# A change to a kernel

A Trainium2 kernel in raw Bass. Each change is traced through the code before it is run; then its result is given, and at the end why.

## The inputs

From the reference program:

~~~python
kernel_name = 'mk_early_fusion_embed_d2_tok_img1024_r4_2883b9'
~~~

The reference program's inputs, by name, type and shape:

~~~text
x: float32 [32, 96, 96, 3]
x_txt: int32 [32, 32]
L0_tok_W_proj: float32 [256, 768]
L0_tok_b_proj: float32 [256]
L0_tok_pos_emb: float32 [36, 256]
L0_txt_weights: float32 [1026, 256]
L0_attn_ln_gamma: float32 [256]
L0_attn_ln_beta: float32 [256]
L0_attn_Wq: float32 [32, 32]
L0_attn_bq: float32 [32]
L0_attn_Wk: float32 [32, 32]
L0_attn_bk: float32 [32]
L0_attn_Wv: float32 [32, 32]
L0_attn_bv: float32 [32]
L0_attn_Wp: float32 [32, 32]
L0_attn_u_bias: float32 [8, 32]
L0_attn_v_bias: float32 [8, 32]
L0_attn_Wo: float32 [256, 256]
L0_attn_bo: float32 [256]
L0_ffn_w1: float32 [1024, 256]
L0_ffn_conv_w: float32 [1024, 1, 3]
L0_ffn_conv_b: float32 [1024]
L0_ffn_w2: float32 [256, 1024]
L1_attn_qkv_w: float32 [48, 256]
L1_attn_qkv_b: float32 [48]
L1_attn_proj_w: float32 [256, 256]
L1_attn_proj_b: float32 [256]
L1_ffn_Wr: float32 [8, 256]
L1_ffn_br: float32 [8]
L1_ffn_W1: float32 [8, 1024, 256]
L1_ffn_b1: float32 [8, 1024]
L1_ffn_W2: float32 [8, 256, 1024]
L1_ffn_b2: float32 [8, 256]
~~~

## The kernel

This version passes the check below. Parts that the changes do not touch are left out, as marked.

~~~python
import numpy as np
import concourse.bass as bass
from concourse import mybir
from contextlib import ExitStack
F32 = mybir.dt.float32
BF16 = mybir.dt.bfloat16
I32 = mybir.dt.int32
U32 = mybir.dt.uint32
ALU = mybir.AluOpType
ACT = mybir.ActivationFunctionType
AX = mybir.AxisListType
RED = bass.bass_isa.ReduceOp
P = 128
B, S_IMG, S_TXT = 32, 36, 32
S = S_IMG + S_TXT
NTOK = B * S
D = 256
C = D // P
TILES = NTOK // P
PAIRS = TILES // 2
LN_STEPS = PAIRS + 1
HALF = 6
PARTS = ((0, 2 * HALF), (2 * HALF, TILES))
PATCH = 768
KP = PATCH // P
EG = 4
EGN = B // EG * S_IMG
NTXT = B * S_TXT
TAB = S_TXT + 2
H, DH = 8, 32
HC = H // C
DEEP = 4
LAG = 5
SP1 = S + 1
FF = 1024
FJ = FF // P
GB = 4
GN = GB * S
GROUPS = B // GB
HS = 16
NREP = 16
E = 8
MAX_TILES = (NTOK + E * (P - 1)) // P
ON_POOL = 8
DOWN_AFTER = 4
EPS = 1e-5
MAGIC = 1.5 * 2.0 ** 23
PSUM_W = 512
WE = C * FF + FJ * D
W_EARLY = 4
DIAG_SLOT, RAW_SLOT = 4, 5
LARGEST_AT = 0
INVERT_AT = 5
ROUND_AT = 2
OUT_AT = 7
DOWN_AT = 4
PE_CHUNKS = (0, 2, 3, 4, 6)
PE_BANKS = (2, 3, 2, 3, 2)
UP_BANKS = (0, 1, 6, 7)
AHEAD = 3
TAPS_LAG = 2
SILU_LAG = 2
def wait(e, sem, v):
    if isinstance(v, int) and v <= 0:
        return
    e.wait_ge(sem, v)
def program(nc, a, out):
    ctx = ExitStack()
    with ctx:
        def sb(name, shape, dt=F32):
            return ctx.enter_context(nc.sbuf_tensor(name, shape, dt))
        def sem(name):
            return ctx.enter_context(nc.semaphore(name))
        moe_w = sb("moe_w", [P, E * WE])
        hT_t = sb("hT", [P, C * NTOK])
        yT_t = sb("yT", [P, C * NTOK])
        tm_t = sb("tm", [P, TILES * D])
        hT = hT_t[:, :].rearrange("p (c n) -> p c n", c=C)
# ... lines 79 to 81 left out
            def __init__(self, tensor, at, end):
                self.tensor, self.at, self.end = tensor, at, end
            def take(self, shape, dt=F32, parts=P):
                n = int(np.prod(shape))
                words = n // 2 if dt == BF16 else n
                v = self.tensor[0:parts, self.at:self.at + words]
                self.at += words
                assert self.at <= self.end, (self.at, self.end)
                if dt != F32:
                    v = v.bitcast(dt)
                if len(shape) == 2:
                    v = v.rearrange("p (a b) -> p a b", a=shape[0])
                if len(shape) == 3:
                    v = v.rearrange("p (a b c) -> p a b c", a=shape[0], b=shape[1])
                return v
        def last_experts():
            return Region(moe_w, (E - 2) * WE, E * WE)
        ident = sb("ident", [P, P])
        identb = sb("identb", [P, P], BF16)
        onesf = sb("onesf", [P, P])
# ... lines 102 to 119 left out
        convw = sb("convw", [P, FJ * 3])
        convb = sb("convb", [P, FJ])
        w1m = sb("w1m", [P, 2])
# ... lines 123 to 141 left out
        stage = [sb(f"stage{i}", [P, 2 * D]) for i in range(2)]
# ... lines 143 to 176 left out
        sv = [r.take([FJ, GN]) for _ in range(2)]
        si = r.take([FJ, GN], BF16)
        uu = [r.take([GB, S + 2]) for _ in range(len(UP_BANKS))]
        tt = {j: r.take([GB, S]) for j in range(FJ) if j not in PE_CHUNKS}
        am = [r.take([GN]) for _ in range(2)]
        r = Region(moe_w, DIAG_SLOT * WE, (DIAG_SLOT + 1) * WE)
        diag = r.take([len(PE_CHUNKS), 3, P])
        mr = [r.take([GN]) for _ in range(2)]
        mi = [r.take([GN]) for _ in range(2)]
        fo = [r.take([C, GN]) for _ in range(2)]
        ziT = yT_t[:, 0:NTOK].bitcast(BF16).rearrange("p (c n) -> p c n", c=C)
        rsb = yT_t[:, NTOK:2 * NTOK]
# ... lines 189 to 240 left out
        GATH = 6
        fg = z3
        ps = ctx.enter_context(nc.psum_tensor("ps", [P, 8, PSUM_W], F32))
        scr = [nc.dram_tensor(f"shift{i}", [H, S * SP1], F32, kind="Internal").ap() for i in range(2)]
        xs = nc.dram_tensor("sorted_rows", [MAX_TILES * P, D], F32, kind="Internal").ap()
        ys = nc.dram_tensor("sorted_out", [MAX_TILES * P, D], F32, kind="Internal").ap()
# ... lines 247 to 263 left out
        (ff_pad, ff_diag, ff_cv, ff_mm, ff_u, ff_t1, ff_t2, ff_t3, ff_s, ff_am, ff_red, ff_mr, ff_mi, ff_mul, ff_si, ff_ops,
         ff_fo, ff_fo_free, ff_res) = [sem(n) for n in (
             "ff_pad ff_diag ff_cv ff_mm ff_u ff_t1 ff_t2 ff_t3 ff_s ff_am ff_red ff_mr ff_mi ff_mul ff_si ff_ops "
             "ff_fo ff_fo_free ff_res").split()]
# ... lines 268 to 284 left out
        def tokps(par):
            return ps[:, par, :]
        def zTps(par):
            return ps[:, 2 + par, :]
        def pairs_then_last(e, step, last):
            step(0, 0, 2)
            step(1, 1, 2)
            with e.Fori(1, PAIRS // 2) as i:
                step(2 * i, 0, 2)
                step(2 * i + 1, 1, 2)
            last(PAIRS, 0, 1)
        def on_pe(g, j):
            return g * len(PE_CHUNKS) + sum(c <= j for c in PE_CHUNKS)
        def on_dve(g, j):
            return g * (FJ - len(PE_CHUNKS)) + sum(c <= j for c in range(FJ) if c not in PE_CHUNKS)
        def batches(e, part, order):
            def step(i, q):
                for name, lag in order:
                    b, turn = DEEP * i + q - lag, (DEEP // 2) * i + (q - lag) // 2
                    if not isinstance(b, int) or 0 <= b < B:
                        part[name](b, (q - lag) % DEEP, turn)
            for s in range(2 * DEEP):
                step(s // DEEP, s % DEEP)
            with e.Fori(2, B // DEEP) as i:
                for q in range(DEEP):
                    step(i, q)
            for s in range(B, B + LAG):
                step(s // DEEP, s % DEEP)
# ... lines 313 to 364 left out
            def rows_in(i, par):
                wait(sp, mo_xTps, i - 1)
                sp.dma_start(xt[par], xs[bass.ds(i * P, P), :]).then_inc(mo_xin[par], 16)
# ... lines 368 to 388 left out
        def _(gp):
# ... lines 390 to 411 left out
            def past(gp):
                gp.sem_inc(pool_past, 1)
            def ln_rstd_all(k):
                for part, (lo, hi) in enumerate(PARTS):
                    n = 2 * k + part + 1
                    gp.wait_ge(ln_mv, n)
                    if k == 0:
                        gp.tensor_scalar(ve[:, lo:hi], var[:, lo:hi], 1.0 + EPS, EPS * EPS,
                                         ALU.mult, ALU.add).then_inc(ln_ve, 1)
                    else:
                        gp.tensor_scalar(ve[:, lo:hi], var[:, lo:hi], EPS, None, ALU.add).then_inc(ln_ve, 1)
                    gp.wait_ge(ln_ve, n)
                    gp.tensor_tensor(rstd[:, lo:hi], ve[:, lo:hi], neg_half[:, lo:hi], ALU.pow).then_inc(ln_rstd, 1)
# ... lines 425 to 460 left out
            gp.wait_ge(q_step, 1)
            gp.wait_ge(ln_tokps, 2 * LN_STEPS)
            pairs_then_last(gp, step_diagonal, step_diagonal)
            for u in uu:
                gp.memset(u[:, :, 0:1], 0.0)
                gp.memset(u[:, :, S + 1:S + 2], 0.0).then_inc(ff_pad, 1)
            def quantise(g, par):
                gp.wait_ge(ff_am, g + 1)
                wait(gp, ff_fo, g - 1)
                past(gp)
                gp.partition_all_reduce(mr[par], am[par], P, RED.absmax).then_inc(ff_red, 1)
                gp.wait_ge(ff_red, g + 1)
                past(gp)
                gp.tensor_scalar(mr[par], mr[par], EPS, 1.0 / 127.0, ALU.max, ALU.mult).then_inc(ff_mr, 1)
                if isinstance(g, int) and g == GROUPS - 1:
                    return
                gp.wait_ge(ff_mi, g + 1)
                gp.tensor_tensor(sv[par], sv[par], mi[par].unsqueeze(1).to_broadcast([P, FJ, GN]),
                                 ALU.mult).then_inc(ff_mul, 1)
            def ff_add(g, par):
                gp.wait_ge(ff_fo, g + 1)
                gp.tensor_tensor(hT[:, :, bass.ds(g * GN, GN)], hT[:, :, bass.ds(g * GN, GN)], fo[par],
                                 ALU.add).then_inc(ff_res, 1)
                gp.wait_ge(ff_res, g + 1)
                gp.sem_inc(ff_fo_free, 1)
            gp.sem_inc(ff_fo_free, 2)
            quantise(0, 0)
            def two_groups(i):
                quantise(2 * i + 1, 1)
                ff_add(2 * i, 0)
                quantise(2 * i + 2, 0)
                ff_add(2 * i + 1, 1)
            two_groups(0)
            with gp.Fori(1, GROUPS // 2 - 1) as i:
                two_groups(i)
            quantise(GROUPS - 1, 1)
            ff_add(GROUPS - 2, 0)
            ff_add(GROUPS - 1, 1)
            ln_rstd_all(2)
            ln_rstd_all(3)
            gp.wait_ge(rt_lg, LN_STEPS)
            gp.iota(rev, [[-1, E]], base=E, channel_multiplier=0,
                    allow_small_or_imprecise_dtypes=True).then_inc(rt_c, 1)
# ... lines 504 to 538 left out
        def _(act):
# ... lines 540 to 552 left out
            def evac_tok(k):
                def step(u, par, n):
                    g = k * LN_STEPS + u
                    act.wait_ge(ln_tokps, g + 1)
                    act.activation(tm_t[:, bass.ds(u * 2 * D, n * D)], tokps(par)[:, 0:n * D],
                                   ACT.Copy).then_inc(ln_tok, 1)
                pairs_then_last(act, step, step)
            def evac_zT(k):
                def step(u, par, n):
                    g = k * LN_STEPS + u
                    act.wait_ge(ln_zT, g + 1)
                    w = n * P
                    if k == 0:
                        for c in range(C):
                            ins = act.activation(yT[:, c, bass.ds(u * 2 * P, w)], zTps(par)[:, c * w:(c + 1) * w],
                                                 ACT.Identity, bias=beta[:, c:c + 1], scale=gamma[:, c:c + 1])
                    elif k == 1:
                        src = zTps(par).bitcast(BF16)[:, 0:C * w].rearrange("p (c n) -> p c n", c=C)
                        act.activation(ziT[:, :, bass.ds(u * 2 * P, w)], src, ACT.Copy)
                        act.wait_ge(q_bps, u + 1)
                        ins = act.activation(rsb[:, bass.ds(u * 2 * P, w)], ps[:, 4 + par, 0:w], ACT.Copy,
                                             scale=w1m[:, 0:1])
                    elif k == 2:
                        src = zTps(par)[:, 0:C * w].rearrange("p (c n) -> p c n", c=C)
                        ins = act.activation(yT[:, :, bass.ds(u * 2 * P, w)], src, ACT.Copy)
                    else:
                        wait(act, rt_lgps, u - 1)
                        src = zTps(par)[:, 0:C * w].rearrange("p (c n) -> p c n", c=C)
                        ins = act.activation(zTs[par][:, :, 0:w], src, ACT.Copy)
                    ins.then_inc(ln_out, 1)
                    if k == 3:
                        act.activation(hT_t[:, bass.ds(u * 2 * D, n * D)], z[par][:, 0:n * D],
                                       ACT.Copy).then_inc(z_kept, 1)
                pairs_then_last(act, step, step)
# ... lines 587 to 618 left out
            def tap_mid(g, j):
                act.wait_ge(ff_u, g * FJ + j + 1)
                wait(act, ff_s, (g - 1) * FJ + j + 1)
                act.activation(tt[j], uu[j % 4][:, :, 1:S + 1], ACT.Identity, bias=convb[:, j:j + 1],
                               scale=convw[:, 3 * j + 1:3 * j + 2]).then_inc(ff_t1, 1)
            def silu(g, gpar, j):
                if j == 0:
                    wait(act, ff_si, g - 1)
                dst = sv[gpar]
                if j in PE_CHUNKS:
                    act.wait_ge(ff_cv, on_pe(g, j))
                    src = ps[:, PE_BANKS[PE_CHUNKS.index(j)], 0:GN]
                    act.activation(dst[:, j], src, ACT.Silu, bias=convb[:, j:j + 1]).then_inc(ff_s, 1)
                else:
                    act.wait_ge(ff_t3, on_dve(g, j))
                    act.activation(dst[:, j].rearrange("p (b s) -> p b s", b=GB), tt[j],
                                   ACT.Silu).then_inc(ff_s, 1)
            def ff_group(g, gpar):
                for j in range(FJ + SILU_LAG):
                    if j < FJ and j not in PE_CHUNKS:
                        tap_mid(g, j)
                    if j >= SILU_LAG:
                        silu(g, gpar, j - SILU_LAG)
            act.wait_ge(ld_ff, 32)
            ff_group(0, 0)
            ff_group(1, 1)
            with act.Fori(1, GROUPS // 2) as i:
                ff_group(2 * i, 0)
                ff_group(2 * i + 1, 1)
            evac_tok(2)
            evac_zT(2)
            def evac_q7(g, par):
                act.wait_ge(a1_qps, g + 1)
                wait(act, a1_wps, g - 1)
                act.activation(q7[par], ps[0:HS, 0, 0:GN], ACT.Identity, bias=bq1[:, 0:1]).then_inc(a1_q, 1)
# ... lines 654 to 702 left out
        def _(dve):
            n = [0]
            def step(ins):
                n[0] += 1
                ins.then_inc(txt_step, 1)
            def after_step():
                dve.wait_ge(txt_step, n[0])
# ... lines 710 to 768 left out
            def stage_in(k, u, par, n):
                g = k * LN_STEPS + u
                wait(dve, ln_tokps, g - 1)
                dve.tensor_copy(stage[par][:, 0:n * D].rearrange("p (c n) -> p c n", c=C),
                                hT[:, :, bass.ds(u * 2 * P, n * P)]).then_inc(ln_staged, 1)
            def stats(k, u, par, n):
                g = k * LN_STEPS + u
                dve.wait_ge(ln_tok, g + 1)
                for m in range(n):
                    ins = dve.bn_stats(bn[:, bass.ds((2 * u + m) * 6, 6)],
                                       tm_t[:, bass.ds((2 * u + m) * D, D)])
                ins.then_inc(ln_bn, 1)
            def moments(k, part):
                lo, hi = PARTS[part]
                b, m = bnv[:, lo:hi], bsum[:, :, lo:hi]
                n = 2 * (2 * k + part)
                dve.wait_ge(ln_bn, k * LN_STEPS + (HALF, LN_STEPS)[part])
                dve.tensor_tensor(m[:, 0], b[:, :, 2], b[:, :, 5], ALU.add)
                dve.tensor_tensor(m[:, 1], b[:, :, 1], b[:, :, 4], ALU.subtract)
                dve.tensor_tensor(m[:, 2], b[:, :, 1], b[:, :, 4], ALU.add).then_inc(ln_ba, 1)
                dve.wait_ge(ln_ba, n + 1)
                dve.scalar_tensor_tensor(m[:, 3], m[:, 1], 0.25, m[:, 1], ALU.mult, ALU.mult)
                dve.tensor_scalar(mean[:, lo:hi], m[:, 2], 0.5, None, ALU.mult).then_inc(ln_ba, 1)
                dve.wait_ge(ln_ba, n + 2)
                dve.scalar_tensor_tensor(var[:, lo:hi], m[:, 0], 1.0 / D, m[:, 3], ALU.mult,
                                         ALU.add).then_inc(ln_mv, 1)
# ... lines 795 to 811 left out
                def step(u, par, n):
                    g = k * LN_STEPS + u
                    wait(dve, ln_zT, g - 1)
                    if k == 3:
                        wait(dve, z_kept, u - 1)
                    for m in range(n):
                        t = 2 * u + m
                        dst = z[par][:, m * D:(m + 1) * D]
                        ins = dve.tensor_scalar(dst, tm_t[:, bass.ds(t * D, D)], mean[:, bass.ds(t, 1)],
                                                rstd[:, bass.ds(t, 1)], ALU.subtract, ALU.mult)
                    ins.then_inc(ln_z, 1)
# ... lines 823 to 902 left out
            def quant_step(u, par, n):
# ... lines 904 to 911 left out
                dve.tensor_scalar(zb[par][:, 0:n * D], tm_t[:, bass.ds(u * 2 * D, n * D)], -MAGIC, None,
                                  ALU.add).then_inc(ln_z, 1)
            dve.wait_ge(ln_tokps, 2 * LN_STEPS)
            pairs_then_last(dve, quant_step, quant_step)
            def dequant(g, j):
                dve.wait_ge(ff_mm, g * FJ + j + 1)
                bg, bj = (g, j - 4) if j >= 4 else (g - 1, j - 4 + FJ)
                if bj in PE_CHUNKS:
                    wait(dve, ff_cv, on_pe(bg, bj))
                else:
                    wait(dve, ff_t3, on_dve(bg, bj))
                dve.tensor_tensor(uu[j % 4][:, :, 1:S + 1], ps[:, UP_BANKS[j % 4], 0:GN].rearrange("p (b s) -> p b s", b=GB),
                                  rsb[:, bass.ds(g * GN, GN)].rearrange("p (b s) -> p b s", b=GB),
                                  ALU.mult).then_inc(ff_u, 1)
            def taps(g, j):
                n = on_dve(g, j)
                dve.wait_ge(ff_t1, n)
                dve.scalar_tensor_tensor(tt[j], uu[j % 4][:, :, 0:S], convw[:, 3 * j:3 * j + 1], tt[j],
                                         ALU.mult, ALU.add).then_inc(ff_t2, 1)
                dve.wait_ge(ff_t2, n)
                dve.scalar_tensor_tensor(tt[j], uu[j % 4][:, :, 2:S + 2], convw[:, 3 * j + 2:3 * j + 3], tt[j],
                                         ALU.mult, ALU.add).then_inc(ff_t3, 1)
            def largest(g, gpar):
                dve.wait_ge(ff_s, (g + 1) * FJ)
                dve.tensor_reduce(am[gpar], sv[gpar].rearrange("p j n -> p n j"), AX.X, ALU.max,
                                  apply_absolute_value=True).then_inc(ff_am, 1)
            def invert(g, gpar):
                dve.wait_ge(ff_mr, g + 1)
                dve.reciprocal(mi[gpar], mr[gpar]).then_inc(ff_mi, 1)
            def round_si(g, gpar):
                dve.wait_ge(ff_mul, g + 1)
                wait(dve, ff_ops, g)
                dve.tensor_scalar(si, sv[gpar], MAGIC, -MAGIC, ALU.add, ALU.add).then_inc(ff_si, 1)
            def ff_out(g, gpar):
                dve.wait_ge(ff_ops, g + 1)
                wait(dve, ff_fo_free, g + 1)
                for c in range(C):
                    ins = dve.scalar_tensor_tensor(fo[gpar][:, c], ps[:, 4 + c, 0:GN], w1m[:, 1:2], mr[gpar],
                                                   ALU.mult, ALU.mult)
                ins.then_inc(ff_fo, 1)
            def ff_group(g, gpar):
                for j in range(FJ + TAPS_LAG):
                    if j < FJ:
                        dequant(g, j)
                    if TAPS_LAG <= j and j - TAPS_LAG not in PE_CHUNKS:
                        taps(g, j - TAPS_LAG)
                    if j == ROUND_AT and (not isinstance(g, int) or g > 1):
                        round_si(g - 2, gpar)
                    if j == LARGEST_AT and (not isinstance(g, int) or g > 0):
                        largest(g - 1, 1 - gpar)
                    if j == OUT_AT and (not isinstance(g, int) or g > 1):
                        ff_out(g - 2, gpar)
                    if j == INVERT_AT and (not isinstance(g, int) or g > 0):
                        invert(g - 1, 1 - gpar)
            dve.wait_ge(ln_out, 2 * LN_STEPS)
            dve.wait_ge(ff_pad, len(UP_BANKS))
            for g in range(4):
                ff_group(g, g % 2)
            with dve.Fori(2, GROUPS // 2) as i:
                ff_group(2 * i, 0)
                ff_group(2 * i + 1, 1)
            def pair_in(*us):
                for u in us:
                    stage_in(2, u, u % 2, 2 if u < PAIRS else 1)
            def pair_stats(*us):
                for u in us:
                    stats(2, u, u % 2, 2 if u < PAIRS else 1)
            round_si(GROUPS - 2, 0)
            largest(GROUPS - 1, 1)
            dve.wait_ge(ff_res, GROUPS - 2)
            pair_in(0, 1)
            ff_out(GROUPS - 2, 0)
            pair_in(2)
            pair_stats(0)
            pair_in(3)
            pair_stats(1)
            invert(GROUPS - 1, 1)
            dve.wait_ge(ff_mi, GROUPS)
            dve.tensor_tensor(sv[1], sv[1], mi[1].unsqueeze(1).to_broadcast([P, FJ, GN]),
                              ALU.mult).then_inc(ff_mul, 1)
            round_si(GROUPS - 1, 1)
# ... lines 993 to 996 left out
            dve.wait_ge(ld_pj, 16)
            dve.tensor_reduce(pj[:, :], pj_raw, AX.X, ALU.add).then_inc(pj_done, 1)
            dve.wait_ge(ff_res, GROUPS - 1)
            pair_in(6)
            pair_stats(4)
            ff_out(GROUPS - 1, 1)
            pair_stats(5, 6)
            moments(2, 0)
            dve.wait_ge(ff_res, GROUPS)
# ... lines 1006 to 1009 left out
            def y_group(g, par):
                dve.tensor_copy(y7[par], yT[:, :, bass.ds(g * GN, GN)]).then_inc(a1_y, 1)
# ... lines 1012 to 1138 left out
        def _(pe):
# ... lines 1140 to 1158 left out
            def to_tokens(k):
                def step(u, par, n):
                    g = k * LN_STEPS + u
                    pe.wait_ge(ln_staged, g + 1)
                    wait(pe, ln_tok, g - 1)
                    for m in range(n):
                        for c in range(C):
                            ins = pe.transpose(tokps(par)[:, m * D + c * P:m * D + (c + 1) * P],
                                               stage[par][:, c * n * P + m * P:c * n * P + (m + 1) * P],
                                               ident[:, :])
                    ins.then_inc(ln_tokps, 1)
                if k != 2:
                    pairs_then_last(pe, step, step)
                else:
                    for u in range(DOWN_AFTER):
                        step(u, u % 2, 2)
                    down(GROUPS - 1)
                    for u in range(DOWN_AFTER, LN_STEPS):
                        step(u, u % 2, 2 if u < PAIRS else 1)
            def to_features(k):
                def step(u, par, n):
                    g = k * LN_STEPS + u
                    pe.wait_ge(ln_z, g + 1)
                    wait(pe, ln_out, g - 1)
                    for c in range(C):
                        for m in range(n):
                            lo = c * n * P + m * P
                            if k == 1:
                                ins = pe.transpose(zTps(par).bitcast(BF16)[:, lo:lo + P],
                                                   zb[par][:, m * D + c * P:m * D + (c + 1) * P], identb[:, :])
                            else:
                                ins = pe.transpose(zTps(par)[:, lo:lo + P],
                                                   z[par][:, m * D + c * P:m * D + (c + 1) * P], ident[:, :])
                    ins.then_inc(ln_zT, 1)
                    if k == 1:
                        pe.wait_ge(q_diag, u + 1)
                        pe.matmul(ps[:, 4 + par, 0:n * P], onesf[:, :], stage[par][:, 0:n * P],
                                  start=True, stop=True).then_inc(q_bps, 1)
                pairs_then_last(pe, step, step)
# ... lines 1198 to 1268 left out
            def up(g, j):
                wait(pe, ff_u, g * FJ + j - 3)
                for c in range(C):
                    ins = pe.matmul(ps[:, UP_BANKS[j % 4], 0:GN], w1v[:, c, j * P:(j + 1) * P],
                                    ziT[:, c, bass.ds(g * GN, GN)], start=(c == 0), stop=(c == C - 1))
                ins.then_inc(ff_mm, 1)
            def convolve(g, j):
                n = PE_CHUNKS.index(j)
                pe.wait_ge(ff_u, g * FJ + j + 1)
                last = [c for c, b in zip(PE_CHUNKS, PE_BANKS) if b == PE_BANKS[n]]
                m = last.index(j)
                bg, bj = (g, last[m - 1]) if m > 0 else (g - 1, last[-1])
                wait(pe, ff_s, bg * FJ + bj + 1)
                for k in range(3):
                    ins = pe.matmul(ps[:, PE_BANKS[n], 0:GN], diag[:, n, k], uu[j % 4][:, :, k:k + S],
                                    start=(k == 0), stop=(k == 2))
                ins.then_inc(ff_cv, 1)
            def down(g):
                pe.wait_ge(ff_si, g + 1)
                wait(pe, ff_fo, g)
                for c in range(C):
                    for j in range(FJ):
                        ins = pe.matmul(ps[:, 4 + c, 0:GN], w2v[:, j, c * P:(c + 1) * P], si[:, j],
                                        start=(j == 0), stop=(j == FJ - 1))
                ins.then_inc(ff_ops, 1)
            def ff_group(g):
                for j in range(AHEAD):
                    up(g, j)
                for j in range(FJ):
                    if j + AHEAD < FJ:
                        up(g, j + AHEAD)
                    if j in PE_CHUNKS:
                        convolve(g, j)
                    if j == DOWN_AT and (not isinstance(g, int) or g > 1):
                        down(g - 2)
            pe.wait_ge(ln_out, 2 * LN_STEPS)
            pe.wait_ge(wq_done, 2)
            pe.wait_ge(ff_diag, 1)
            for g in range(3):
                ff_group(g)
            with pe.Fori(3, GROUPS) as g:
                ff_group(g)
            down(GROUPS - 2)
            to_tokens(2)
            to_features(2)
            def q_of7(g, par):
                pe.wait_ge(a1_y, g + 1)
                wait(pe, a1_q, g)
                for c in range(C):
                    ins = pe.matmul(ps[0:HS, 0, 0:GN], wqkv_v[:, c, 0:HS], y7[par][:, c],
                                    start=(c == 0), stop=(c == C - 1))
                ins.then_inc(a1_qps, 1)
# ... lines 1321 to 1479 left out
def lay_out(i):
    def cols(v):
        return v.reshape(-1, P).T
    def feat(w):
        return w.T.reshape(-1, P, w.shape[0]).transpose(1, 0, 2)
# ... lines 1485 to 1489 left out
    def every(v):
        return np.broadcast_to(v.reshape(1, -1), (P, v.size))
# ... lines 1492 to 1507 left out
    return {
# ... lines 1509 to 1518 left out
        "bq": np.tile(i["L0_attn_bq"], HC).reshape(P, 1),
        "bk": np.tile(i["L0_attn_bk"], HC).reshape(P, 1),
        "bv": np.tile(i["L0_attn_bv"], HC).reshape(P, 1),
# ... lines 1522 to 1540 left out
def kernel(**inputs):
# ... lines 1542 to 1546 left out
    for name, v in lay_out({k: _np.asarray(v) for k, v in inputs.items()}).items():
        v = _np.ascontiguousarray(v)
        arrays[f"in_{name}"] = v
        args[name] = nc.dram_tensor(f"in_{name}", v.shape, mybir.dt.from_np(v.dtype), kind="ExternalInput").ap()
    out = nc.dram_tensor("out_rows", (NTOK, D), F32, kind="ExternalOutput").ap()
# ... lines 1552 to 1555 left out
~~~

## The check

Each version is built for the chip and then run in the instruction-level simulator with its race detector on. The run must end, and the outputs must be finite and agree with the reference within bounds. A version can fail by a data race, a semaphore race, a deadlock, NaN or inf, wrong values, a read of memory that it has not written, or a refusal by the build. The simulator fills memory that was never written with NaN and refuses most reads of bytes that still belong to an earlier tile.

## Change 1, to the kernel above

~~~diff
--- before.py
+++ after.py
@@ -42,24 +42,20 @@
 E = 8
 MAX_TILES = (NTOK + E * (P - 1)) // P
 ON_POOL = 8
-DOWN_AFTER = 4
 EPS = 1e-5
 MAGIC = 1.5 * 2.0 ** 23
 PSUM_W = 512
 WE = C * FF + FJ * D
 W_EARLY = 4
 DIAG_SLOT, RAW_SLOT = 4, 5
-LARGEST_AT = 0
-INVERT_AT = 5
-ROUND_AT = 2
-OUT_AT = 7
-DOWN_AT = 4
-PE_CHUNKS = (0, 2, 3, 4, 6)
-PE_BANKS = (2, 3, 2, 3, 2)
-UP_BANKS = (0, 1, 6, 7)
-AHEAD = 3
-TAPS_LAG = 2
-SILU_LAG = 2
+JP = FJ // 2
+NPAIR = GROUPS * JP
+PE_CHUNKS = (0, 2, 4, 5, 6, 7)
+DVE_CHUNKS = (1, 3)
+UP_BANKS = (0, 6)
+CONV_BANKS = (2, 3)
+SCALE_BANK = 4
+DOWN_BANK = 5
 def wait(e, sem, v):
     if isinstance(v, int) and v <= 0:
         return
@@ -176,13 +172,22 @@
         r = last_experts()
         sv = [r.take([FJ, GN]) for _ in range(2)]
         si = r.take([FJ, GN], BF16)
-        uu = [r.take([GB, S + 2]) for _ in range(len(UP_BANKS))]
-        tt = {j: r.take([GB, S]) for j in range(FJ) if j not in PE_CHUNKS}
+        tt = {j: r.take([GB, S]) for j in DVE_CHUNKS}
+        mt = r.take([2, GN])
         am = [r.take([GN]) for _ in range(2)]
+        mrs = r.take([GN])
+        dgi = r.take([GB, S], parts=S)
+        dgs = r.take([GB, S], parts=S)
+        tk_max = r.take([GB], parts=S)
+        tk_s = r.take([GB], parts=S)
+        tk_inv = r.take([GB], parts=S)
+        tk_out = r.take([GB], parts=S)
+        r = Region(tm_t, TILES * D - JP * 2 * GB * (S + 2), TILES * D)
+        uu = [r.take([2, GB, S + 2]) for _ in range(JP)]
+        r = Region(tm_t, 0, TILES * D // 2)
+        av = [r.take([2, GN]) for _ in range(2)]
         r = Region(moe_w, DIAG_SLOT * WE, (DIAG_SLOT + 1) * WE)
         diag = r.take([len(PE_CHUNKS), 3, P])
-        mr = [r.take([GN]) for _ in range(2)]
-        mi = [r.take([GN]) for _ in range(2)]
         fo = [r.take([C, GN]) for _ in range(2)]
         ziT = yT_t[:, 0:NTOK].bitcast(BF16).rearrange("p (c n) -> p c n", c=C)
         rsb = yT_t[:, NTOK:2 * NTOK]
@@ -261,10 +266,9 @@
              sem(n) for n in (
                  "at_bias at_pbps at_pbd at_y at_qkps at_qkv at_vps at_v at_posps at_posp at_cps at_s at_mx "
                  "at_sub at_p at_pTps at_pT at_ctxps at_rz at_ctx at_ctxTps at_ctxT at_wops at_res at_ones").split()]
-        (ff_pad, ff_diag, ff_cv, ff_mm, ff_u, ff_t1, ff_t2, ff_t3, ff_s, ff_am, ff_red, ff_mr, ff_mi, ff_mul, ff_si, ff_ops,
-         ff_fo, ff_fo_free, ff_res) = [sem(n) for n in (
-             "ff_pad ff_diag ff_cv ff_mm ff_u ff_t1 ff_t2 ff_t3 ff_s ff_am ff_red ff_mr ff_mi ff_mul ff_si ff_ops "
-             "ff_fo ff_fo_free ff_res").split()]
+        (ff_pad, ff_diag, ff_cv, ff_mm, ff_u, ff_t1, ff_t2, ff_s, ff_av, ff_mx, ff_tps, ff_scale, ff_dgs, ff_ips, ff_sps, ff_mr, ff_mul, ff_si, ff_ops, ff_fo, ff_res) = [sem(n) for n in (
+             "ff_pad ff_diag ff_cv ff_mm ff_u ff_t1 ff_t2 ff_s ff_av ff_mx ff_tps ff_scale "
+             "ff_dgs ff_ips ff_sps ff_mr ff_mul ff_si ff_ops ff_fo ff_res").split()]
         (a1_y, a1_qps, a1_kps, a1_q, a1_k, a1_vps, a1_v, a1_wps, a1_w, a1_ops, a1_o, a1_pps, a1_res) = [
             sem(n) for n in (
                 "a1_y a1_qps a1_kps a1_q a1_k a1_vps a1_v a1_wps a1_w a1_ops a1_o a1_pps a1_res").split()]
@@ -296,7 +300,7 @@
         def on_pe(g, j):
             return g * len(PE_CHUNKS) + sum(c <= j for c in PE_CHUNKS)
         def on_dve(g, j):
-            return g * (FJ - len(PE_CHUNKS)) + sum(c <= j for c in range(FJ) if c not in PE_CHUNKS)
+            return g * len(DVE_CHUNKS) + sum(c <= j for c in DVE_CHUNKS)
         def batches(e, part, order):
             def step(i, q):
                 for name, lag in order:
@@ -461,41 +465,24 @@
             gp.wait_ge(q_step, 1)
             gp.wait_ge(ln_tokps, 2 * LN_STEPS)
             pairs_then_last(gp, step_diagonal, step_diagonal)
+            gp.wait_ge(ln_z, 2 * LN_STEPS)
             for u in uu:
-                gp.memset(u[:, :, 0:1], 0.0)
-                gp.memset(u[:, :, S + 1:S + 2], 0.0).then_inc(ff_pad, 1)
-            def quantise(g, par):
-                gp.wait_ge(ff_am, g + 1)
-                wait(gp, ff_fo, g - 1)
-                past(gp)
-                gp.partition_all_reduce(mr[par], am[par], P, RED.absmax).then_inc(ff_red, 1)
-                gp.wait_ge(ff_red, g + 1)
-                past(gp)
-                gp.tensor_scalar(mr[par], mr[par], EPS, 1.0 / 127.0, ALU.max, ALU.mult).then_inc(ff_mr, 1)
-                if isinstance(g, int) and g == GROUPS - 1:
-                    return
-                gp.wait_ge(ff_mi, g + 1)
-                gp.tensor_tensor(sv[par], sv[par], mi[par].unsqueeze(1).to_broadcast([P, FJ, GN]),
-                                 ALU.mult).then_inc(ff_mul, 1)
-            def ff_add(g, par):
-                gp.wait_ge(ff_fo, g + 1)
-                gp.tensor_tensor(hT[:, :, bass.ds(g * GN, GN)], hT[:, :, bass.ds(g * GN, GN)], fo[par],
-                                 ALU.add).then_inc(ff_res, 1)
-                gp.wait_ge(ff_res, g + 1)
-                gp.sem_inc(ff_fo_free, 1)
-            gp.sem_inc(ff_fo_free, 2)
-            quantise(0, 0)
-            def two_groups(i):
-                quantise(2 * i + 1, 1)
-                ff_add(2 * i, 0)
-                quantise(2 * i + 2, 0)
-                ff_add(2 * i + 1, 1)
-            two_groups(0)
-            with gp.Fori(1, GROUPS // 2 - 1) as i:
-                two_groups(i)
-            quantise(GROUPS - 1, 1)
-            ff_add(GROUPS - 2, 0)
-            ff_add(GROUPS - 1, 1)
+                gp.memset(u[:, :, :, 0:1], 0.0)
+                gp.memset(u[:, :, :, S + 1:S + 2], 0.0).then_inc(ff_pad, 1)
+            def scale_diagonal(g):
+                gp.wait_ge(ff_scale, 5 * g + 4)
+                wait(gp, ff_sps, g)
+                gp.tensor_tensor(dgs, ident[0:S, 0:S].unsqueeze(1).to_broadcast([S, GB, S]),
+                                 tk_out.unsqueeze(2).to_broadcast([S, GB, S]), ALU.mult).then_inc(ff_dgs, 1)
+            def ff_add(g):
+                gp.wait_ge(ff_fo, 2 * g + 2)
+                at = slice(g * GN, (g + 1) * GN)
+                gp.tensor_tensor(hT[:, :, at], hT[:, :, at], fo[g % 2], ALU.add).then_inc(ff_res, 1)
+            for g in range(GROUPS + 1):
+                if g < GROUPS:
+                    scale_diagonal(g)
+                if g > 0:
+                    ff_add(g - 1)
             ln_rstd_all(2)
             ln_rstd_all(3)
             gp.wait_ge(rt_lg, LN_STEPS)
@@ -617,35 +604,52 @@
             evac_tok(1)
             evac_zT(1)
             def tap_mid(g, j):
-                act.wait_ge(ff_u, g * FJ + j + 1)
+                act.wait_ge(ff_u, JP * g + j // 2 + 1)
                 wait(act, ff_s, (g - 1) * FJ + j + 1)
-                act.activation(tt[j], uu[j % 4][:, :, 1:S + 1], ACT.Identity, bias=convb[:, j:j + 1],
+                act.activation(tt[j], uu[j // 2][:, j % 2, :, 1:S + 1], ACT.Identity, bias=convb[:, j:j + 1],
                                scale=convw[:, 3 * j + 1:3 * j + 2]).then_inc(ff_t1, 1)
-            def silu(g, gpar, j):
+            def silu(g, j):
                 if j == 0:
                     wait(act, ff_si, g - 1)
-                dst = sv[gpar]
+                dst = sv[g % 2]
                 if j in PE_CHUNKS:
                     act.wait_ge(ff_cv, on_pe(g, j))
-                    src = ps[:, PE_BANKS[PE_CHUNKS.index(j)], 0:GN]
+                    src = ps[:, CONV_BANKS[(on_pe(g, j) - 1) % 2], 0:GN]
                     act.activation(dst[:, j], src, ACT.Silu, bias=convb[:, j:j + 1]).then_inc(ff_s, 1)
                 else:
-                    act.wait_ge(ff_t3, on_dve(g, j))
+                    act.wait_ge(ff_t2, 2 * on_dve(g, j))
                     act.activation(dst[:, j].rearrange("p (b s) -> p b s", b=GB), tt[j],
                                    ACT.Silu).then_inc(ff_s, 1)
-            def ff_group(g, gpar):
-                for j in range(FJ + SILU_LAG):
-                    if j < FJ and j not in PE_CHUNKS:
-                        tap_mid(g, j)
-                    if j >= SILU_LAG:
-                        silu(g, gpar, j - SILU_LAG)
+            def magnitude(g, k):
+                act.wait_ge(ff_s, g * FJ + 2 * k + 2)
+                wait(act, ff_mx, 4 * g + 1 if k > 1 else 4 * g - 2 + k)
+                act.activation(av[k % 2], sv[g % 2][:, 2 * k:2 * k + 2], ACT.Abs).then_inc(ff_av, 1)
+            def out_scale(g):
+                act.wait_ge(ff_sps, g + 1)
+                wait(act, ff_fo, 2 * g)
+                act.activation(mrs, ps[:, SCALE_BANK, 0:GN], ACT.Copy).then_inc(ff_mr, 1)
             act.wait_ge(ld_ff, 32)
-            ff_group(0, 0)
-            ff_group(1, 1)
-            with act.Fori(1, GROUPS // 2) as i:
-                ff_group(2 * i, 0)
-                ff_group(2 * i + 1, 1)
-            evac_tok(2)
+            for g in range(GROUPS):
+                tap_mid(g, 1)
+                silu(g, 0)
+                if g > 1:
+                    out_scale(g - 2)
+                tap_mid(g, 3)
+                for j in range(1, FJ):
+                    silu(g, j)
+                    if j % 2 == 1:
+                        magnitude(g, j // 2)
+            out_scale(GROUPS - 2)
+            def tok_step(u):
+                act.wait_ge(ln_tokps, 2 * LN_STEPS + u + 1)
+                n = 2 if u < PAIRS else 1
+                act.activation(tm_t[:, u * 2 * D:(u * 2 + n) * D], tokps(u % 2)[:, 0:n * D],
+                               ACT.Copy).then_inc(ln_tok, 1)
+            for u in range(4):
+                tok_step(u)
+            out_scale(GROUPS - 1)
+            for u in range(4, LN_STEPS):
+                tok_step(u)
             evac_zT(2)
             def evac_q7(g, par):
                 act.wait_ge(a1_qps, g + 1)
@@ -913,96 +917,120 @@
                                   ALU.add).then_inc(ln_z, 1)
             dve.wait_ge(ln_tokps, 2 * LN_STEPS)
             pairs_then_last(dve, quant_step, quant_step)
-            def dequant(g, j):
-                dve.wait_ge(ff_mm, g * FJ + j + 1)
-                bg, bj = (g, j - 4) if j >= 4 else (g - 1, j - 4 + FJ)
-                if bj in PE_CHUNKS:
-                    wait(dve, ff_cv, on_pe(bg, bj))
-                else:
-                    wait(dve, ff_t3, on_dve(bg, bj))
-                dve.tensor_tensor(uu[j % 4][:, :, 1:S + 1], ps[:, UP_BANKS[j % 4], 0:GN].rearrange("p (b s) -> p b s", b=GB),
-                                  rsb[:, bass.ds(g * GN, GN)].rearrange("p (b s) -> p b s", b=GB),
-                                  ALU.mult).then_inc(ff_u, 1)
+            def dequant(n):
+                g, p = n // JP, n % JP
+                dve.wait_ge(ff_mm, n + 1)
+                if g > 0:
+                    wait(dve, ff_cv, on_pe(g - 1, 2 * p + 1))
+                    wait(dve, ff_t2, 2 * on_dve(g - 1, 2 * p + 1))
+                b = UP_BANKS[n % 2]
+                dve.tensor_tensor(uu[p][:, :, :, 1:S + 1],
+                                  ps[:, b:b + 2, 0:GN].rearrange("p j (b s) -> p j b s", b=GB),
+                                  rsb[:, g * GN:(g + 1) * GN].rearrange("p (b s) -> p b s", b=GB)
+                                  .unsqueeze(1).to_broadcast([P, 2, GB, S]), ALU.mult).then_inc(ff_u, 1)
             def taps(g, j):
                 n = on_dve(g, j)
+                u = uu[j // 2][:, j % 2]
                 dve.wait_ge(ff_t1, n)
-                dve.scalar_tensor_tensor(tt[j], uu[j % 4][:, :, 0:S], convw[:, 3 * j:3 * j + 1], tt[j],
+                dve.scalar_tensor_tensor(tt[j], u[:, :, 0:S], convw[:, 3 * j:3 * j + 1], tt[j],
                                          ALU.mult, ALU.add).then_inc(ff_t2, 1)
-                dve.wait_ge(ff_t2, n)
-                dve.scalar_tensor_tensor(tt[j], uu[j % 4][:, :, 2:S + 2], convw[:, 3 * j + 2:3 * j + 3], tt[j],
-                                         ALU.mult, ALU.add).then_inc(ff_t3, 1)
-            def largest(g, gpar):
-                dve.wait_ge(ff_s, (g + 1) * FJ)
-                dve.tensor_reduce(am[gpar], sv[gpar].rearrange("p j n -> p n j"), AX.X, ALU.max,
-                                  apply_absolute_value=True).then_inc(ff_am, 1)
-            def invert(g, gpar):
+                dve.wait_ge(ff_t2, 2 * n - 1)
+                dve.scalar_tensor_tensor(tt[j], u[:, :, 2:S + 2], convw[:, 3 * j + 2:3 * j + 3], tt[j],
+                                         ALU.mult, ALU.add).then_inc(ff_t2, 1)
+            def larger(g, k):
+                dve.wait_ge(ff_av, JP * g + k + 1)
+                wait(dve, ff_mx, 4 * g + k - 1)
+                dve.tensor_tensor(mt, av[0] if k == 1 else mt, av[k % 2], ALU.max).then_inc(ff_mx, 1)
+            def largest(g):
+                dve.wait_ge(ff_mx, 4 * g + 3)
+                wait(dve, ff_tps, g - 1)
+                dve.tensor_tensor(am[g % 2], mt[:, 0], mt[:, 1], ALU.max).then_inc(ff_mx, 1)
+            def token_scales(g):
+                dve.wait_ge(ff_tps, g + 1)
+                dve.tensor_reduce(tk_max, ps[0:S, SCALE_BANK, 0:GB * P].rearrange("p (b k) -> p b k", b=GB),
+                                  AX.X, ALU.max).then_inc(ff_scale, 1)
+                dve.wait_ge(ff_scale, 5 * g + 1)
+                dve.tensor_scalar(tk_s, tk_max, EPS, 1.0 / 127.0, ALU.max, ALU.mult).then_inc(ff_scale, 1)
+                dve.wait_ge(ff_scale, 5 * g + 2)
+                dve.reciprocal(tk_inv, tk_s).then_inc(ff_scale, 1)
+                wait(dve, ff_dgs, g)
+                dve.tensor_scalar(tk_out, tk_s, w1m[0:S, 1:2], None, ALU.mult).then_inc(ff_scale, 1)
+                dve.wait_ge(ff_scale, 5 * g + 3)
+                wait(dve, ff_ips, g)
+                dve.tensor_tensor(dgi, ident[0:S, 0:S].unsqueeze(1).to_broadcast([S, GB, S]),
+                                  tk_inv.unsqueeze(2).to_broadcast([S, GB, S]), ALU.mult).then_inc(ff_scale, 1)
+            def scale_up(g, half):
+                dve.wait_ge(ff_ips, g + 1)
+                x = sv[g % 2][:, half * JP:(half + 1) * JP]
+                dve.tensor_tensor(x, x, ps[:, SCALE_BANK, 0:GN].unsqueeze(1).to_broadcast([P, JP, GN]),
+                                  ALU.mult).then_inc(ff_mul, 1)
+            def round_si(g):
+                dve.wait_ge(ff_mul, 2 * g + 2)
+                wait(dve, ff_ops, 2 * g)
+                dve.tensor_scalar(si, sv[g % 2], MAGIC, -MAGIC, ALU.add, ALU.add).then_inc(ff_si, 1)
+            def ff_out_half(g, c):
+                dve.wait_ge(ff_ops, 2 * g + c + 1)
                 dve.wait_ge(ff_mr, g + 1)
-                dve.reciprocal(mi[gpar], mr[gpar]).then_inc(ff_mi, 1)
-            def round_si(g, gpar):
-                dve.wait_ge(ff_mul, g + 1)
-                wait(dve, ff_ops, g)
-                dve.tensor_scalar(si, sv[gpar], MAGIC, -MAGIC, ALU.add, ALU.add).then_inc(ff_si, 1)
-            def ff_out(g, gpar):
-                dve.wait_ge(ff_ops, g + 1)
-                wait(dve, ff_fo_free, g + 1)
-                for c in range(C):
-                    ins = dve.scalar_tensor_tensor(fo[gpar][:, c], ps[:, 4 + c, 0:GN], w1m[:, 1:2], mr[gpar],
-                                                   ALU.mult, ALU.mult)
-                ins.then_inc(ff_fo, 1)
-            def ff_group(g, gpar):
-                for j in range(FJ + TAPS_LAG):
-                    if j < FJ:
-                        dequant(g, j)
-                    if TAPS_LAG <= j and j - TAPS_LAG not in PE_CHUNKS:
-                        taps(g, j - TAPS_LAG)
-                    if j == ROUND_AT and (not isinstance(g, int) or g > 1):
-                        round_si(g - 2, gpar)
-                    if j == LARGEST_AT and (not isinstance(g, int) or g > 0):
-                        largest(g - 1, 1 - gpar)
-                    if j == OUT_AT and (not isinstance(g, int) or g > 1):
-                        ff_out(g - 2, gpar)
-                    if j == INVERT_AT and (not isinstance(g, int) or g > 0):
-                        invert(g - 1, 1 - gpar)
-            dve.wait_ge(ln_out, 2 * LN_STEPS)
-            dve.wait_ge(ff_pad, len(UP_BANKS))
-            for g in range(4):
-                ff_group(g, g % 2)
-            with dve.Fori(2, GROUPS // 2) as i:
-                ff_group(2 * i, 0)
-                ff_group(2 * i + 1, 1)
+                wait(dve, ff_res, g - 1)
+                dve.tensor_tensor(fo[g % 2][:, c], ps[:, DOWN_BANK, 0:GN], mrs, ALU.mult).then_inc(ff_fo, 1)
             def pair_in(*us):
                 for u in us:
+                    dve.wait_ge(ff_res, min(u + 1, GROUPS))
                     stage_in(2, u, u % 2, 2 if u < PAIRS else 1)
             def pair_stats(*us):
                 for u in us:
                     stats(2, u, u % 2, 2 if u < PAIRS else 1)
-            round_si(GROUPS - 2, 0)
-            largest(GROUPS - 1, 1)
-            dve.wait_ge(ff_res, GROUPS - 2)
+            dve.wait_ge(ln_out, 2 * LN_STEPS)
+            dve.wait_ge(ff_pad, JP)
+            dequant(0)
+            for g in range(GROUPS):
+                dequant(JP * g + 1)
+                if g > 0:
+                    larger(g - 1, 3)
+                    largest(g - 1)
+                taps(g, 1)
+                dequant(JP * g + 2)
+                if g > 0:
+                    token_scales(g - 1)
+                taps(g, 3)
+                if g > 1:
+                    ff_out_half(g - 2, 0)
+                dequant(JP * g + 3)
+                larger(g, 1)
+                if g > 1:
+                    ff_out_half(g - 2, 1)
+                if g > 0:
+                    scale_up(g - 1, 0)
+                if g + 1 < GROUPS:
+                    dequant(JP * g + 4)
+                larger(g, 2)
+                if g > 0:
+                    scale_up(g - 1, 1)
+                    round_si(g - 1)
+            larger(GROUPS - 1, 3)
+            largest(GROUPS - 1)
             pair_in(0, 1)
-            ff_out(GROUPS - 2, 0)
+            token_scales(GROUPS - 1)
+            ff_out_half(GROUPS - 2, 0)
             pair_in(2)
+            ff_out_half(GROUPS - 2, 1)
+            scale_up(GROUPS - 1, 0)
+            scale_up(GROUPS - 1, 1)
+            round_si(GROUPS - 1)
             pair_stats(0)
             pair_in(3)
             pair_stats(1)
-            invert(GROUPS - 1, 1)
-            dve.wait_ge(ff_mi, GROUPS)
-            dve.tensor_tensor(sv[1], sv[1], mi[1].unsqueeze(1).to_broadcast([P, FJ, GN]),
-                              ALU.mult).then_inc(ff_mul, 1)
-            round_si(GROUPS - 1, 1)
             pair_in(4)
             pair_stats(2)
             pair_in(5)
             pair_stats(3)
+            ff_out_half(GROUPS - 1, 0)
+            ff_out_half(GROUPS - 1, 1)
             dve.wait_ge(ld_pj, 16)
             dve.tensor_reduce(pj[:, :], pj_raw, AX.X, ALU.add).then_inc(pj_done, 1)
-            dve.wait_ge(ff_res, GROUPS - 1)
             pair_in(6)
-            pair_stats(4)
-            ff_out(GROUPS - 1, 1)
-            pair_stats(5, 6)
+            pair_stats(4, 5, 6)
             moments(2, 0)
-            dve.wait_ge(ff_res, GROUPS)
             pair_in(7, 8)
             pair_stats(7, 8)
             moments(2, 1)
@@ -1167,14 +1195,7 @@
                                                stage[par][:, c * n * P + m * P:c * n * P + (m + 1) * P],
                                                ident[:, :])
                     ins.then_inc(ln_tokps, 1)
-                if k != 2:
-                    pairs_then_last(pe, step, step)
-                else:
-                    for u in range(DOWN_AFTER):
-                        step(u, u % 2, 2)
-                    down(GROUPS - 1)
-                    for u in range(DOWN_AFTER, LN_STEPS):
-                        step(u, u % 2, 2 if u < PAIRS else 1)
+                pairs_then_last(pe, step, step)
             def to_features(k):
                 def step(u, par, n):
                     g = k * LN_STEPS + u
@@ -1266,50 +1287,91 @@
             to_features(1)
             w1v = w1i.rearrange("p (c f) -> p c f", c=C)
             w2v = w2i.rearrange("p (j d) -> p j d", j=FJ)
-            def up(g, j):
-                wait(pe, ff_u, g * FJ + j - 3)
-                for c in range(C):
-                    ins = pe.matmul(ps[:, UP_BANKS[j % 4], 0:GN], w1v[:, c, j * P:(j + 1) * P],
-                                    ziT[:, c, bass.ds(g * GN, GN)], start=(c == 0), stop=(c == C - 1))
+            def up(n):
+                g, p = n // JP, n % JP
+                wait(pe, ff_u, n - 1)
+                for m in range(2):
+                    j = 2 * p + m
+                    for c in range(C):
+                        ins = pe.matmul(ps[:, UP_BANKS[n % 2] + m, 0:GN], w1v[:, c, j * P:(j + 1) * P],
+                                        ziT[:, c, g * GN:(g + 1) * GN], start=(c == 0), stop=(c == C - 1))
                 ins.then_inc(ff_mm, 1)
             def convolve(g, j):
-                n = PE_CHUNKS.index(j)
-                pe.wait_ge(ff_u, g * FJ + j + 1)
-                last = [c for c, b in zip(PE_CHUNKS, PE_BANKS) if b == PE_BANKS[n]]
-                m = last.index(j)
-                bg, bj = (g, last[m - 1]) if m > 0 else (g - 1, last[-1])
-                wait(pe, ff_s, bg * FJ + bj + 1)
+                n = on_pe(g, j) - 1
+                pe.wait_ge(ff_u, JP * g + j // 2 + 1)
+                if n > 1:
+                    before = PE_CHUNKS[(n - 2) % len(PE_CHUNKS)]
+                    wait(pe, ff_s, (n - 2) // len(PE_CHUNKS) * FJ + before + 1)
                 for k in range(3):
-                    ins = pe.matmul(ps[:, PE_BANKS[n], 0:GN], diag[:, n, k], uu[j % 4][:, :, k:k + S],
-                                    start=(k == 0), stop=(k == 2))
+                    ins = pe.matmul(ps[:, CONV_BANKS[n % 2], 0:GN], diag[:, PE_CHUNKS.index(j), k],
+                                    uu[j // 2][:, j % 2, :, k:k + S], start=(k == 0), stop=(k == 2))
                 ins.then_inc(ff_cv, 1)
-            def down(g):
+            def largest_T(g):
+                pe.wait_ge(ff_mx, 4 * g + 4)
+                wait(pe, ff_mr, g)
+                for b in range(GB):
+                    ins = pe.transpose(ps[0:S, SCALE_BANK, b * P:(b + 1) * P], am[g % 2][:, b * S:(b + 1) * S],
+                                       ident[:, :])
+                ins.then_inc(ff_tps, 1)
+            def spread_inverse(g):
+                pe.wait_ge(ff_scale, 5 * g + 5)
+                pe.matmul(ps[:, SCALE_BANK, 0:GN], onesf[0:S, :], dgi.rearrange("p b s -> p (b s)"),
+                          start=True, stop=True).then_inc(ff_ips, 1)
+            def spread_scale(g):
+                pe.wait_ge(ff_mul, 2 * g + 2)
+                pe.wait_ge(ff_dgs, g + 1)
+                pe.matmul(ps[:, SCALE_BANK, 0:GN], onesf[0:S, :], dgs.rearrange("p b s -> p (b s)"),
+                          start=True, stop=True).then_inc(ff_sps, 1)
+            def down(g, c):
                 pe.wait_ge(ff_si, g + 1)
-                wait(pe, ff_fo, g)
-                for c in range(C):
-                    for j in range(FJ):
-                        ins = pe.matmul(ps[:, 4 + c, 0:GN], w2v[:, j, c * P:(c + 1) * P], si[:, j],
-                                        start=(j == 0), stop=(j == FJ - 1))
+                wait(pe, ff_fo, 2 * g + c)
+                for j in range(FJ):
+                    ins = pe.matmul(ps[:, DOWN_BANK, 0:GN], w2v[:, j, c * P:(c + 1) * P], si[:, j],
+                                    start=(j == 0), stop=(j == FJ - 1))
                 ins.then_inc(ff_ops, 1)
-            def ff_group(g):
-                for j in range(AHEAD):
-                    up(g, j)
-                for j in range(FJ):
-                    if j + AHEAD < FJ:
-                        up(g, j + AHEAD)
-                    if j in PE_CHUNKS:
-                        convolve(g, j)
-                    if j == DOWN_AT and (not isinstance(g, int) or g > 1):
-                        down(g - 2)
+            def tokens2(*us):
+                for u in us:
+                    pe.wait_ge(ln_staged, 2 * LN_STEPS + u + 1)
+                    wait(pe, ln_tok, 2 * LN_STEPS + u - 1)
+                    n = 2 if u < PAIRS else 1
+                    for m in range(n):
+                        for c in range(C):
+                            ins = pe.transpose(tokps(u % 2)[:, m * D + c * P:m * D + (c + 1) * P],
+                                               stage[u % 2][:, c * n * P + m * P:c * n * P + (m + 1) * P],
+                                               ident[:, :])
+                    ins.then_inc(ln_tokps, 1)
             pe.wait_ge(ln_out, 2 * LN_STEPS)
             pe.wait_ge(wq_done, 2)
             pe.wait_ge(ff_diag, 1)
-            for g in range(3):
-                ff_group(g)
-            with pe.Fori(3, GROUPS) as g:
-                ff_group(g)
-            down(GROUPS - 2)
-            to_tokens(2)
+            up(0)
+            up(1)
+            for g in range(GROUPS):
+                for p in range(JP):
+                    if p == 0 and g > 1:
+                        spread_scale(g - 2)
+                    if p == 1 and g > 0:
+                        largest_T(g - 1)
+                    if p == 2 and g > 0:
+                        spread_inverse(g - 1)
+                    for j in (2 * p, 2 * p + 1):
+                        if j in PE_CHUNKS:
+                            convolve(g, j)
+                    if JP * g + p + 2 < NPAIR:
+                        up(JP * g + p + 2)
+                    if p < C and g > 1:
+                        down(g - 2, p)
+            spread_scale(GROUPS - 2)
+            down(GROUPS - 2, 0)
+            tokens2(0, 1)
+            largest_T(GROUPS - 1)
+            down(GROUPS - 2, 1)
+            spread_inverse(GROUPS - 1)
+            tokens2(2, 3)
+            spread_scale(GROUPS - 1)
+            down(GROUPS - 1, 0)
+            tokens2(4, 5)
+            down(GROUPS - 1, 1)
+            tokens2(6, 7, 8)
             to_features(2)
             def q_of7(g, par):
                 pe.wait_ge(a1_y, g + 1)
~~~

### Trace

**Step 1. Hunks in order.**
- Constants: pairs of chunks (JP=4, NPAIR=32), PE_CHUNKS (0,2,4,5,6,7), DVE_CHUNKS (1,3), banks up 0/1 and 6/7, conv 2/3, scale 4, down 5.
- Buffers: uu and av move into tm_t; mt, mrs, dgi, dgs and tk_* join the last-expert region; mr and mi leave; diag grows.
- Semaphores: ff_t3, ff_am, ff_red, ff_mi, ff_fo_free go; ff_av, ff_mx, ff_tps, ff_scale, ff_dgs, ff_ips, ff_sps come. ff_ops and ff_fo now count twice per group.
- Pool: the all-reduce and multiply go; scale_diagonal comes; `ff_add` is unrolled.
- ACT: tap_mid, silu, magnitude, out_scale, tok_step.
- DVE: dequant by pairs, larger/largest, token_scales, scale_up, half outputs, new tail.
- PE: up by pairs, convolve on alternating banks, largest_T, two spreads, down by halves, tokens2.

**Step 2. Space and aliasing.** GROUPS=8, GN=272, TILES=17, LN_STEPS=9. tm_t has 4352 words. uu takes 4·2·4·70=2240, at 2112..4352; av takes 1088, at 0..1088. The last-expert region has 8192: sv 4352, si 1088, tt 544, mt 544, am 544, mrs 272, dgi 272, dgs 272, tk 16, total 7904. Slot 4: 2304+1088=3392 of 4096. All fit.

Could uu's pads overwrite tm_t while the quantiser reads it? `gp.wait_ge(ln_z, 2 * LN_STEPS)` is 18, the last quant_step. DVE waits ff_pad 4, so every dequant, and through it every av write, comes later.

Could tok_step overwrite live data? Steps 0..3 write 0..2048, over av only. Largest(7) has waited ff_mx 31, so larger(7,3) has finished before stage_in. tok_step(4) reaches 2048..2560, over uu; its ln_tokps follows all convolutions on PE, whose matmuls complete in program order, and taps(7,·) ended before silu(7,3). Ordered.

**Step 3. Up, dequant, taps, convolve.** up(n) waits ff_u n-1, the dequant of n-2, which used the same bank pair. dequant(0) waits ff_mm 1. dequant(13) is g=3, p=1: ff_cv on_pe(2,3)=14, and ff_t2 2·on_dve(2,3)=12, so chunks 2 and 3 of group 2 have been consumed. dequant(31) asks ff_cv on_pe(6,7)=42. tap_mid's read is covered through ff_t1 and taps.

taps counts n=2g+1 and 2g+2; its increments are 2n-1 and 2n, and silu waits 2n. The operands have three free dims ([2,4,68]), one of the two inputs from PSUM, across two banks; the Trainium skill's advanced details allow a multi-bank read in one instruction.

convolve: n=2 (g0, chunk 4) waits ff_s 1 (silu 0). n=6 (g1, chunk 0) waits ff_s 7 (silu 6). n=47 waits ff_s 7·8+5+1=62, chunk 5 being n=45. silu uses the same parity. Bank reuse is closed.

**Step 4. Magnitudes.** ff_mx per group: larger 1, 2, 3, then largest, 4g+1..4g+4. magnitude k=0 writes av[0], last read by larger(g-1,2): 4g-2, which is the wait. k=1 waits 4g-1. k=2 and k=3 wait 4g+1, larger(g,1), which read both. larger k=1 waits 4g (largest done with mt). largest waits ff_tps g-1, the transpose of the same am two groups earlier. Every reuse has its wait.

**Step 5. Bank 4.** The sequence is spread_scale(g-1), transpose(g), spread_inverse(g), spread_scale(g). largest_T waits ff_mr g, so out_scale(g-1) has read. Transposes write [68,128] at columns 0..512, one full bank. spread_inverse waits ff_scale 5g+5, after the reduction and dgi. spread_scale waits ff_mul 2g+2, both scale_up reads, and ff_dgs g+1.

Does the spread give the right token? am[:, b·68+s] lands at partition s; dgi[k,b,s] is inv[k,b] where k=s; the ones-matmul over 68 rows leaves inv[s,b] at b·68+s on every partition. tk_out carries w1m as ff_out did. The clamp by EPS and 1/127 are kept. scale_up has a single PSUM input, and Pool touches SBUF only.

tk_s, tk_inv and dgi are each read after ff_scale 5g+2, 5g+2, 5g+3. tk_out waits ff_dgs g for its Pool reader; dgi waits ff_ips g; dgs waits ff_sps g.

**Step 6. sv, si, bank 5, fo, mrs.** silu(g,0) waits ff_si g-1, round_si(g-2). round_si waits ff_ops 2g, both downs of g-1. down(g,c) waits ff_fo 2g+c, the preceding half read out of bank 5. out_scale(g) waits ff_fo 2g for mrs. A half waits ff_res g-1 for fo's parity, and ff_add waits 2g+2. Correct counts.

**Step 7. Is there a cycle in a middle group, g=3?** PE p=0: spread_scale(1) needs ff_mul 4, issued in DVE group 2, and ff_dgs 2, whose Pool step precedes ff_add(1). convolve(3,0), up(14), down(1,0): ff_si 2 and ff_fo 2 come from group 2. p=1: largest_T(2) needs ff_mx 12, issued right after dequant(13), and ff_mr 2 from out_scale(1). up(15) waits ff_u 14; down(1,1) waits ff_fo 3. DVE reaches that half after token_scales(2) and taps(3,3); tap_mid(3,3) follows out_scale(1). No PE instruction behind down(1,1) is needed for it. p=2: token_scales(2) is ahead. larger(3,2) needs silu 5, hence convolve(3,5) at p=2. No circle. In group 0 the preissued up(0) and up(1) feed dequant(0) and dequant(1).

**Step 8. Tail.** PE: scale(6), down(6,0), tokens 0,1, largest_T(7), down(6,1), inverse(7), tokens 2,3. Tokens 2,3 need pair_in(3), after round_si(7), which needs ff_ops 14 and ff_ips 8: both precede. Stats(0) needs ln_tok 19; ACT runs tok_step(0) after out_scale(6). out_scale(7) stands after tok_step(3), then scale(7) supplies ff_sps 8. down(7,0) needs ff_fo 14, already issued. tokens 4,5 need ln_tok 21 and 22, steps 2 and 3. down(7,1) needs ff_fo 15. pair_in(6) waits ff_res 7. Progress holds.

stage_in(u) needs hT columns below 256(u+1); `min(u + 1, GROUPS)` groups cover 272(u+1), and u=8 waits 8. Banks 0/1 are free: dequant(30) precedes stage_in on DVE, in order and through the ff chain.

**Step 9. Removed names and unseen lines.** The uses of ff_t3, ff_am, ff_red, ff_mi and ff_fo_free that are printed have gone. Lines that fill diag or load the last experts are left out; a wait there on the doubled ff_ops or ff_fo cannot be judged. ACT.Abs is in every table set according to the Trainium skill's ScalarE page. First reads of mt, mrs, dgs and am all follow their writers (`av[0] if k == 1 else mt` avoids an unwritten mt).

**Step 10. Forecast.** No printed place yields a fault. The riskiest new access is uu and av inside tm_t, closed by `gp.wait_ge(ln_z, 2 * LN_STEPS)` at the start and by the ln_staged/ln_tokps chain at the end. The remaining doubt lies in unseen waits. The version is expected to pass.

Verdict before the run: it passes the check (chance of passing: 80 in 100).

### Result

The version passed the check. It also gave the right result on a Trainium2 chip.

## Why change 1 passed

A near version failed with a data race:

~~~text
PsumBankConflict: PSUM bank conflict (core 0): PE WRITE(ps) and the earlier Activation READ(ps) both use PSUM bank 4, partitions 0-31, and nothing orders them: the earlier instruction is Activation instruction #255 and engine PE is only synchronized with Activation instructions through #252.
Prior Instruction I-1238 : ACT Activation wait:S[ff_sps]>=1 out=[dt.float32@moe_w_set+31648:[[32768, 128], [1, 272]]] in=[dt.float32@ps_set+2048:[[4096, 128], [1, 272]], 0, 1, 0] func=ActivationFunctionType.Copy  update:S[ff_mr]++1
[cut]
~~~

From that version to this one:

~~~diff
--- before.py
+++ after.py
@@ -1309,5 +1309,5 @@
             def largest_T(g):
                 pe.wait_ge(ff_mx, 4 * g + 4)
-                wait(pe, ff_mr, g - 1)
+                wait(pe, ff_mr, g)
                 for b in range(GB):
                     ins = pe.transpose(ps[0:S, SCALE_BANK, b * P:(b + 1) * P], am[g % 2][:, b * S:(b + 1) * S],
~~~

It holds because every reuse of PSUM bank 4 (`SCALE_BANK`) waits for the last reader. The easiest place to break is the return from one group's output scale to the next group's transposes. In PE group 2, `spread_scale(0)` fills the bank, ACT's `out_scale(0)` copies it to `mrs`, and PE then issues `largest_T(1)` into the same bank.

The printed `wait(pe, ff_mr, g)` with g=1 waits for `ff_mr` 1, which `out_scale(0)` raises. The other wait, `ff_mx` 8, cannot replace it: it leads back to `magnitude(1, 3)`, in ACT's group 1, while `out_scale(0)` stands in ACT's group 2.

The near version had `g - 1`, so for g=1 the value 0 made the helper return without a wait. Its message names a PE write to bank 4 and ACT #255, which waits `S[ff_sps]>=1` and updates `ff_mr`: `out_scale(0)`. PE was synchronized only through #252. The PE instruction is not printed; likely it is `largest_T(1)`.

The rule is stated by the message, and the PSUM page of the Trainium skill agrees: a TensorE write and a ScalarE read of one bank and quadrant must be ordered, or the chip raises `PSUM_COLLISION` when the two fall at the same time. The near version on a chip: not run.

The trace in hindsight. Step 5 decided it: "largest_T waits ff_mr g, so out_scale(g-1) has read" is the line that the near version lacked.

One statement in step 5 is false: "tk_s, tk_inv and dgi are each read after ff_scale 5g+2, 5g+2, 5g+3". `tk_s` is read after 5g+2, `tk_inv` after 5g+3, and `dgi` by PE after 5g+5, which the same step had given correctly. The conclusion stands.

Step 10 names the `uu` and `av` aliasing in `tm_t` as the riskiest access; the near run failed at bank 4 instead.

Step 9 left the unprinted waits open; for this version the pass settles them in the simulator, and the correct chip result covers that run.

To carry over. When several producers take turns in one PSUM bank, check for each write that its wait count reaches the last read of the preceding content, with the first groups' numbers put in: an off-by-one can turn the first wait into none.
